# A change to a kernel

A Trainium2 kernel in raw Bass. Each change is traced through the code before it is run; then its result is given, and at the end why.

## The inputs

From the reference program:

~~~python
kernel_name = 'mk_gnn_ffn_d1_gnn_r8_6712c6'
~~~

The reference program's inputs, by name, type and shape:

~~~text
x: float32 [12500, 256]
src: int32 [200000]
dst: int32 [200000]
edge_weight: float32 [200000]
L0_gnn_W: float32 [256, 256]
L0_gnn_b: float32 [256]
L0_ffn_W_gat: float32 [256, 16]
L0_ffn_att_src: float32 [4, 4]
L0_ffn_att_dst: float32 [4, 4]
L0_ffn_b_gat: float32 [16]
L0_ffn_ln_gamma: float32 [16]
L0_ffn_ln_beta: float32 [16]
L0_ffn_W1: float32 [4, 256, 512]
L0_ffn_b1: float32 [4, 512]
L0_ffn_W2: float32 [4, 512, 256]
L0_ffn_b2: float32 [4, 256]
L0_ffn_edge_index: int32 [2, 131072]
~~~

## The kernel

This version passes the check below. Parts that the changes do not touch are left out, as marked.

~~~python
from contextlib import ExitStack
import concourse.bass as bass
from concourse import mybir
F32 = mybir.dt.float32
BF16 = mybir.dt.bfloat16
I32 = mybir.dt.int32
ALU = mybir.AluOpType
ACT = mybir.ActivationFunctionType
AX_X = mybir.AxisListType.X
ds = bass.ds
P = 128
NODES = 12500
FEAT = 256
TILES = -(-NODES // P)
# ... lines 15 to 17 left out
CH = 7
CHUNKS = TILES // CH
# ... lines 20 to 22 left out
GT = 4
GROUPS = -(-ETILES // GT)
# ... lines 25 to 27 left out
RING = 8
HALVES = FEAT // P
GEDGES = 131072
GCOLS = GEDGES // P
KEY_SHIFT = 14
KEY_TOP = 1 << 28
HCOLS = 32
HPIECES = GCOLS // HCOLS
HEADS, EXPERTS = 4, 4
HID = 2 * FEAT
HE = HEADS * EXPERTS
FB = HID // P
# ... lines 40 to 46 stand in the diff
SLOPE = 0.2
class Shared:
    pass
class Count:
    def __init__(self, eng, sem, start=0):
        self.eng, self.sem, self.n = eng, sem, start
    def inc(self, ins):
        self.n += 1
        return ins.then_inc(self.sem, 1)
    def done(self, ins):
        self.inc(ins)
        self.eng.wait_ge(self.sem, self.n)
def build(nc, x, src, dst, edge_weight, W, b, W_gat, att_src, att_dst, b_gat, gamma, beta,
# ... lines 60 to 66 left out
    m.row_dram = dram("row_dram", (NPAD, ROWF))
    m.adst_dram = dram("adst_dram", (NPAD, HEADS))
    m.adst_first = dram("adst_first", (GEDGES, HEADS))
    m.state_dram = dram("state_dram", (GEDGES, STATE))
    with ExitStack() as top:
        def sem(name):
            return top.enter_context(nc.semaphore(name))
# ... lines 74 to 78 left out
        m.eps = keep("eps", [P, 1])
# ... lines 80 to 84 left out
        m.last_pos = keep("last_pos", [P, TILES], I32)
        m.has_edges = keep("has_edges", [P, TILES])
        m.node_row = keep("node_row", [P, TILES, ROWF])
# ... lines 88 to 92 left out
            def sb(name, shape, dt=F32):
                return part1.enter_context(nc.sbuf_tensor(name, shape, dt))
# ... lines 95 to 105 left out
        m.w1 = keep("w1", [P, HALVES, EXPERTS, HID])
# ... lines 107 to 114 left out
def layernorm_and_plan(nc, sem, x, src, dst, ew, feats, m):
    with ExitStack() as ctx:
        def sb(name, shape, dt):
            return ctx.enter_context(nc.sbuf_tensor(name, shape, dt))
# ... lines 119 to 129 left out
        ge = sb("ge", [P, GROUPS], F32)
# ... lines 131 to 143 left out
        s_past = sem("a_past")
# ... lines 145 to 155 left out
        def _(sp):
# ... lines 157 to 164 left out
            def load(c, k):
                sp.dma_start(xin[:, k, :, :], x_tiles[:, ds(c * CH, CH), :]).then_inc(s_xin[k], 16)
            def store(c, k, n):
                sp.wait_ge(s_norm, n)
                sp.dma_start(f_tiles[:, ds(c * CH, CH), :], xout[:, k, :, :]).then_inc(s_out[k], 16)
# ... lines 170 to 175 left out
            for k in range(2):
# ... lines 177 to 180 left out
                else:
                    sp.dma_start(xin[:, k, 0:CH - 1, :], x_tiles[:, c * CH:FULL_TILES, :]).then_inc(s_xin[k], 16)
                    sp.wait_ge(s_clear, 1)
                    sp.dma_start(xin[0:LAST_ROWS, k, CH - 1, :], x[FULL_TILES * P:NODES, :]).then_inc(s_xin[k], 16)
            for k in range(2):
                store(CHUNKS - 2 + k, k, CHUNKS - 1 + k)
            for k in range(2):
                sp.wait_ge(s_out[k], 16 * (CHUNKS // 2))
        @block.gpsimd
        def _(pool):
# ... lines 191 to 197 left out
            pool.memset(m.eps[:], LN_EPS).then_inc(s_const, 1)
# ... lines 199 to 205 left out
            pool.affine_select(out=last_sel[:], in_=last_sel[:], compare_op=ALU.not_equal, fill=1.0,
                               base=1 - P, pattern=[[0, P]], channel_multiplier=1).then_inc(s_const, 1)
        @block.scalar
        def _(act):
            act.wait_ge(s_const, 1)
            with act.Fori(0, CHUNKS // 2) as i:
                for k in range(2):
                    act.wait_ge(s_var, i * 2 + (k + 1))
                    act.activation(rstd[:, k, :], mv[:, k, :, 1], ACT.Sqrt, bias=m.eps[:, 0:1]).then_inc(s_std, 1)
        @block.vector
        def _(v):
# ... lines 217 to 220 left out
            for n, t in enumerate((m.dst_t, m.src_t, m.ew_t)):
# ... lines 222 to 224 left out
                v.sem_inc(s_ev, 1)
# ... lines 226 to 244 left out
            v.sem_inc(s_ev, 1)
# ... lines 246 to 259 left out
            v.sem_inc(s_ev, 1)
            def normalise(i, k, last=False):
# ... lines 262 to 267 left out
                v.sem_inc(s_past, 1)
# ... lines 269 to 272 left out
                v.reciprocal(rstd[:, k, :], rstd[:, k, :]).then_inc(s_v, 1)
# ... lines 274 to 288 left out
            v.wait_ge(s_norm, CHUNKS - 2)
            v.memset(xin[:, 1, CH - 1, :], 0.0).then_inc(s_clear, 1)
            normalise(CHUNKS // 2 - 1, 1, last=True)
            v.wait_ge(s_norm, CHUNKS)
# ... lines 293 to 310 left out
def weighted_sums(nc, sem, feats, edge_index, x, W, b, W_gat, m):
    XS = 4
    with ExitStack() as ctx:
        def sb(name, shape, dt=F32):
            return ctx.enter_context(nc.sbuf_tensor(name, shape, dt))
        def pb(name, cols=512):
            return ctx.enter_context(nc.psum_tensor(name, [P, cols], F32))
        rows = sb("rows", [P, RING, GT, FEAT])
        idx = sb("idx", [P, 2, RING, GT], I32)
# ... lines 320 to 343 left out
        s_got = [sem(f"b_gathered{k}") for k in range(RING)]
        s_past = sem("b_past")
# ... lines 346 to 352 left out
        s_a = sem("b_scalar")
# ... lines 354 to 376 left out
        def _(sp):
# ... lines 378 to 382 left out
            with sp.Fori(1, full_rounds + 1) as i:
                for k in range(RING):
                    sp.wait_ge(s_got[k], i * (16 * GT))
                    sp.sem_inc(s_ready, 1)
            for k in range(left):
                sp.wait_ge(s_got[k], (full_rounds + 1) * 16 * GT)
                sp.sem_inc(s_ready, 1)
        @block.gpsimd
        def _(pool):
            def indices(i, half):
# ... lines 393 to 395 left out
                pool.sem_inc(s_past, 1)
            def gather(k, half):
                for j in range(GT):
                    pool.indirect_dma_start(rows[:, k, j, :], None, feats,
                                            bass.IndirectOffsetOnAxis(ap=idx[:, half, k, j:j + 1], axis=0)
                                            ).then_inc(s_got[k], 16)
            def refill(i, k, half):
                end = pool.value_load(m.group_end[0:1, ds(i * RING + (k - RING), 1)], min_val=1, max_val=STEPS)
                pool.wait_ge(s_mm, end)
                pool.sem_inc(s_past, 1)
# ... lines 406 to 417 left out
            c.inc(pool.affine_select(out=shift_dn[:], in_=shift_dn[:], compare_op=ALU.not_equal, fill=1.0,
                                     base=1, pattern=[[-1, P]], channel_multiplier=1))
# ... lines 420 to 433 left out
        def _(act):
# ... lines 435 to 440 left out
            def tile(j, r):
# ... lines 442 to 448 left out
                if not real or 2 <= j < TILES + 2:
                    n = j - 2
                    if not real or n >= 2:
                        act.wait_ge(s_x1o[par], j * 8 - (16 + 8 * par))
                        act.sem_inc(s_past, 1)
                    act.activation(x1[:, par, :], psX[:, 0:FEAT], ACT.Copy, accum_out=m.mean[:, ds(n, 1)]
                                   ).then_inc(s_a, 1)
                    act.wait_ge(s_a, j * 2 - 3)
                    act.sem_inc(s_past, 1)
                    act.mul(m.mean[:, ds(n, 1)], m.mean[:, ds(n, 1)], -1.0 / FEAT).then_inc(s_a, 1)
                    act.dma_start(m.x1_dram.rearrange("(t p) f -> t p f", p=P)[ds(n, 1), :, :].rearrange(
                        "t p f -> p (t f)"), x1[:, par, :]).then_inc(s_x1o[par], 16)
                    act.wait_ge(s_a, j * 2 - 2)
                    act.sem_inc(s_past, 1)
# ... lines 463 to 474 left out
            act.sem_inc(s_evac, 1)
# ... lines 476 to 550 left out
        def _(v):
            c = Count(v, s_s)
            def one_hots(s, r, first=False):
# ... lines 554 to 556 left out
                v.tensor_scalar(rel[:, r, :], m.dst_t[:, ds(g * GT, GT)], m.step_base[:, ds(s, 1)], None,
                                ALU.subtract).then_inc(s_rel, 1)
# ... lines 559 to 605 left out
            def sort_piece(n, buf):
# ... lines 607 to 617 left out
                if 9 <= n < PIECES - 1:
                    v.sem_inc(s_turn, 1)
                return buf
            def sort_end(buf):
# ... lines 622 to 629 left out
                v.sem_inc(s_turn, 1)
# ... lines 631 to 647 left out
def attention_terms(nc, sem, att_src, att_dst, m):
    with ExitStack() as ctx:
        def sb(name, shape, dt=F32):
            return ctx.enter_context(nc.sbuf_tensor(name, shape, dt))
# ... lines 652 to 672 left out
        def _(act):
            act.activation(std[:], m.rstd[:], ACT.Sqrt, bias=m.eps[:, 0:1], scale=1.0 / FEAT).then_inc(s_std, 1)
# ... lines 675 to 680 left out
        def _(v):
# ... lines 682 to 686 left out
            c.done(v.tensor_tensor(m.node_row[:, :, 0:HE], m.node_row[:, :, 0:HE],
                                   m.rstd[:, :, None].to_broadcast([P, TILES, HE]), ALU.mult))
            v.wait_ge(s_att, 32)
            for q, o in enumerate((m.node_row[:, :, HE:ROWF], m.node_dst[:])):
                c.done(v.tensor_tensor(prod[:, q, :, :], m.node_row[:, :, 0:HE],
                                       att[:, q:q + 1, :].to_broadcast([P, TILES, HE]), ALU.mult))
                c.done(v.tensor_reduce(o, prod[:, q, :, :].rearrange("p t (h e) -> p t h e", e=EXPERTS), AX_X,
                                       ALU.add))
                v.sem_inc(s_row, 1)
def late_experts(nc, sem, ctx, m, name, first, pairs):
    def sb(what, shape):
        return ctx.enter_context(nc.sbuf_tensor(f"{name}_{what}", shape, F32))
    def pb(what, shape):
        return ctx.enter_context(nc.psum_tensor(f"{name}_{what}", shape, F32))
    lane = Shared()
# ... lines 702 to 708 left out
    psY = pb("ps_y_turned", [P, HALVES, N2])
    s_x, s_yn, s_ty, s_yt = (sem(f"{name}_{w}") for w in ("x_loaded", "normed", "y_turned", "yt_ready"))
    s_l1 = sem(f"{name}_layer1")
    s_hid = sem(f"{name}_hidden_ready")
    s_l2 = sem(f"{name}_layer2")
# ... lines 714 to 720 stand in the diff
        def normalise(n):
            act.wait_ge(s_x, n * 16 + 16)
            act.sem_inc(s_past, 1)
            for t in range(2):
                q = act.activation(yn[:, t, :], xl[:, t, :], ACT.Identity,
                                   scale=m.rstd[:, ds((first + n) * 2 + t, 1)],
                                   bias=m.shift[:, ds((first + n) * 2 + t, 1)])
# ... lines 728 to 731 left out
        def hidden(e):
            n = u * EXPERTS + e
            for q in range(2):
# ... lines 735 to 737 left out
                for f in range(2):
                    t = act.activation(hid[:, e % 2, 2 * q + f, :], psL[(e % 2) * 2 + q][:, f, :], ACT.Gelu,
                                       bias=m.b1c[:, e, 2 * q + f:2 * q + f + 1])
                t.then_inc(s_hid, 1)
        def store(e):
# ... lines 743 to 747 left out
            act.dma_start(m.y_dram.rearrange("(t p) e f -> p t e f", p=P)[:, ds((first + u) * 2, 2), e, :],
                          yo[:, e % 2, :, :]).then_inc(s_st[e % 2], 16)
        if u is None:
            for s, start in ((s_hid, 4), (s_l2, 2), (s_yo, 2)):
                act.sem_inc(s, start)
            for s in s_st:
                act.sem_inc(s, 16)
# ... lines 755 to 757 left out
            return
        hidden(0)
        if more:
            load(u + 1)
        hidden(1)
# ... lines 763 to 775 stand in the diff
            for t in range(2):
                for h in range(HALVES):
                    q = pe.transpose(psY[:, h, t * P:(t + 1) * P], yn[:, t, h * P:(h + 1) * P], m.ident[:])
            q.then_inc(s_ty, 1)
        def layer1(e):
# ... lines 781 to 783 left out
            for q in range(2):
                pe.wait_ge(s_hid, n * 2 + (q + 1))
                for f in range(2):
                    for h in range(HALVES):
                        t = pe.matmul(psL[(e % 2) * 2 + q][:, f, :],
                                      m.w1[:, h, e, (2 * q + f) * P:(2 * q + f + 1) * P],
# ... lines 790 to 807 left out
        if more:
# ... lines 809 to 814 left out
    def scalar(act, start, stop):
        if start == 0:
            scalar_pair(act, None, True)
        if start < min(stop, pairs - 1):
            with act.Fori(start, min(stop, pairs - 1)) as u:
                scalar_pair(act, u, True)
        if stop == pairs:
            scalar_pair(act, pairs - 1, False)
    def tensor(pe, start, stop):
        if start == 0:
            tensor_pair(pe, None, True)
        if start < min(stop, pairs - 1):
            with pe.Fori(start, min(stop, pairs - 1)) as u:
                tensor_pair(pe, u, True)
        if stop == pairs:
            tensor_pair(pe, pairs - 1, False)
# ... lines 831 to 837 stand in the diff
        def sb(name, shape, dt):
            return ctx.enter_context(nc.sbuf_tensor(name, shape, dt))
        GB, SLOTS = 16, 4
        BATCHES = GCOLS // GB
        WEIGHT_LOADS = HALVES + FB + 2 * EXPERTS
        w1, w2, b1c, b2r = m.w1, m.w2, m.b1c, m.b2r
# ... lines 844 to 848 left out
        got = sb("got", [P, SLOTS, GB, STATE], F32)
        idx = sb("d_idx", [P, SLOTS, GB], I32)
        lo = sb("lo", [P, GCOLS], BF16)
        hi = sb("hi", [P, GCOLS], BF16)
        hot_lo = sb("hot_lo", [P, HCOLS, P], BF16)
        hot_hi = sb("hot_hi", [P, HCOLS, TILES], BF16)
        di = hot_lo[:].rearrange("p a b -> p (a b)").bitcast(I32)[:, 0:2 * GCOLS].rearrange("p (n j) -> p n j", n=2)
        iota_b = sb("iota_b", [P, P], BF16)
        zero_b = sb("zero_b", [P, P], BF16)
        before = sb("before", [P, P], F32)
# ... lines 859 to 861 left out
        sidx = sb("sidx", [P, 2, CH], I32)
        sdat = sb("sdat", [P, 2, CH, HEADS], F32)
# ... lines 864 to 873 left out
        s_got = [sem(f"d_gathered{k}") for k in range(SLOTS)]
        s_past = sem("d_past")
        s_mv = [sem(f"d_moved{k}") for k in range(SLOTS)]
        s_v, s_hh, s_hm = sem("d_count_vector"), sem("d_hot"), sem("d_hist")
# ... lines 878 to 881 left out
        def _(sp):
            sp.dma_start(di[:, 0, :], edge_index[1, :].rearrange("(p j) -> p j", p=P)).then_inc(s_ei, 16)
            for k in range(HALVES):
                sp.dma_start(w1[:, k, :, :], W1[:, k * P:(k + 1) * P, :].rearrange("e p n -> p e n")).then_inc(s_w, 16)
            for k in range(FB):
                sp.dma_start(w2[:, k, :, :], W2[:, k * P:(k + 1) * P, :].rearrange("e p n -> p e n")).then_inc(s_w, 16)
            for e in range(EXPERTS):
                sp.dma_start(b2r[:, e, :], b2[e:e + 1, :].to_broadcast([P, FEAT])).then_inc(s_w, 16)
# ... lines 890 to 892 left out
            def move(i, k):
                sp.wait_ge(s_got[k], i * (16 * GB) + 16 * GB)
                sp.dma_start(m.states[:, ds(i * (SLOTS * GB) + k * GB, GB), :], got[:, k, :, :]
                             ).then_inc(s_mv[k], 16)
# ... lines 897 to 899 left out
            for k in range(SLOTS):
                sp.wait_ge(s_mv[k], 16 * (BATCHES // SLOTS))
        @block.gpsimd
        def _(pool):
# ... lines 904 to 912 left out
            def batch(i, k, first=False):
                if not first:
                    pool.wait_ge(s_mv[k], i * 16)
                pool.tensor_copy(idx[:, k, :], m.src_sorted[:, ds(i * (SLOTS * GB) + k * GB, GB)]
                                 ).then_inc(s_pi, 1)
                pool.wait_ge(s_pi, i * SLOTS + (k + 1))
                pool.sem_inc(s_past, 1)
                for j in range(GB):
                    pool.indirect_dma_start(got[:, k, j, 0:ROWF], None, m.row_dram,
                                            bass.IndirectOffsetOnAxis(ap=idx[:, k, j:j + 1], axis=0)
                                            ).then_inc(s_got[k], 16)
# ... lines 924 to 929 left out
            def spread(i, k, first=False):
                if not first:
                    pool.wait_ge(s_sc[k], i * (16 * CH))
                pool.tensor_copy(sidx[:, k, :], m.first_pos[:, ds((i * 2 + k) * CH, CH)])
                pool.tensor_copy(sdat[:, k, :, :], m.node_dst[:, ds((i * 2 + k) * CH, CH), :]).then_inc(s_sd, 1)
                pool.wait_ge(s_sd, i * 2 + (k + 1))
                pool.sem_inc(s_past, 1)
# ... lines 937 to 945 left out
            for k in range(2):
                pool.wait_ge(s_sc[k], 16 * CH * (CHUNKS // 2))
        @block.scalar
        def _(act):
# ... lines 950 to 953 left out
            def hidden(n, e, first=False):
                for q in range(2):
# ... lines 956 to 958 left out
                    for f in range(2):
                        t = act.activation(hid[:, e % 2, 2 * q + f, :], psL[(e % 2) * 2 + q][:, f, :], ACT.Gelu,
                                           bias=b1c[:, e, 2 * q + f:2 * q + f + 1])
# ... lines 962 to 966 left out
            def pair(i, k, first=False, last=False):
                for e in range(EXPERTS):
                    hidden(i * EXPERTS + e, e, first=first and e < 2)
                    if e == 0 and not last:
                        load(i + 2, k)
                    if e >= 1:
                        store(i * EXPERTS + (e - 1), e - 1, i)
                    elif not first:
                        store(i * EXPERTS - 1, EXPERTS - 1, i - 1)
# ... lines 976 to 988 left out
        def _(pe):
# ... lines 990 to 1021 left out
            def pair(i, k, first=False):
                for e in range(EXPERTS):
                    if e == 2 and not (isinstance(i, int) and i == EARLY_PAIRS - 1):
                        turn(i + 1)
                    layer1(i, k, i * EXPERTS + e, e, first=first and e < 2)
                    if e >= 1:
                        layer2(i * EXPERTS + (e - 1), e - 1, first=first and e < 3)
                    elif not first:
                        layer2(i * EXPERTS - 1, EXPERTS - 1)
            def count(q):
                pe.wait_ge(s_hh, q + 1)
                for j in range(HCOLS):
                    t = pe.matmul(psC[:, 0:TILES], hot_lo[:, j, :], hot_hi[:, j, :], start=False, stop=False)
                t.then_inc(s_hm, 1)
            turn(0)
            pair(0, 0, first=True)
            with pe.Fori(0, HLOOP) as u:
                for k in range(2):
                    count(u * 2 + k)
                    pair(u * 2 + (k + 1), (k + 1) % 2)
# ... lines 1042 to 1045 left out
            with pe.Fori(HLOOP, (EARLY_PAIRS - 1) // 2 - 1) as u:
                for k in range(2):
                    pair(u * 2 + (k + 1), (k + 1) % 2)
            pair(EARLY_PAIRS - 2, 1)
            pair(EARLY_PAIRS - 1, 0)
            layer2(EARLY_PAIRS * EXPERTS - 1, EXPERTS - 1)
        @block.vector
        def _(v):
            c = Count(v, s_v)
            v.wait_ge(s_ei, 16)
            c.done(v.tensor_scalar(di[:, 1, :], di[:, 0, :], P - 1, None, ALU.bitwise_and))
            c.done(v.tensor_copy(lo[:], di[:, 1, :]))
            c.done(v.tensor_scalar(di[:, 1, :], di[:, 0, :], 7, None, ALU.arith_shift_right))
# ... lines 1059 to 1072 stand in the diff
                    v.wait_ge(s_st[e], i * 16)
                v.tensor_tensor(yo[:, e, :, :], psO[e % 2][:], b2r[:, e:e + 1, :].to_broadcast([P, 2, FEAT]),
                                ALU.add).then_inc(s_yo, 1)
            def normalise(i, k):
                v.wait_ge(s_x[k], (i // 2) * 16 + 16 if isinstance(i, int) else i * 8 + (16 - 8 * k))
                if not isinstance(i, int) or i >= 1:
                    v.wait_ge(s_ty, i)
                for t in range(2):
                    o = v.tensor_scalar(yn[:, t, :], xd[:, k, t, :], m.mean[:, ds(i * 2 + t, 1)],
                                        m.rstd[:, ds(i * 2 + t, 1)], ALU.subtract, ALU.mult)
                o.then_inc(s_yn, 1)
# ... lines 1084 to 1090 stand in the diff
                for e in range(EXPERTS):
                    if e == 3 and between:
                        between()
# ... lines 1094 to 1099 stand in the diff
                v.sem_inc(s_cnt, 1)
                v.wait_ge(s_hm, HPIECES + 2)
                c.done(v.tensor_copy(tot[:], psC[:, P:P + TILES]))
                c.done(v.tensor_tensor_scan(pos[:, 0, :], m.ones[:, 0:TILES], tot[:], 0.0, ALU.mult, ALU.add))
                c.done(v.tensor_tensor(pos[:, 0, :], pos[:, 0, :], tot[:], ALU.subtract))
                c.done(v.tensor_tensor(pos[:, 0, :], pos[:, 0, :], psC[:, 2 * P:2 * P + TILES], ALU.add))
                c.inc(v.tensor_scalar(m.has_edges[:], cnt[:], 0.5, None, ALU.is_gt))
                c.done(v.tensor_tensor(pos[:, 1, :], pos[:, 0, :], cnt[:], ALU.add))
                c.done(v.tensor_scalar(cnt[:], m.has_edges[:], -4.0 * GEDGES, 4.0 * GEDGES, ALU.mult, ALU.add))
                c.inc(v.tensor_tensor(m.first_pos[:], pos[:, 0, :], cnt[:], ALU.add))
                c.done(v.scalar_tensor_tensor(m.last_pos[:], pos[:, 1, :], -1.0, cnt[:], ALU.add, ALU.add))
# ... lines 1111 to 1124 stand in the diff
                    pair(u * 2 + (k + 1), 1 - k)
            pair(EARLY_PAIRS - 2, 1)
            pair(EARLY_PAIRS - 1, 0)
def segment_softmax(nc, sem, m):
    with ExitStack() as ctx:
        def sb(name, shape, dt=F32):
            return ctx.enter_context(nc.sbuf_tensor(name, shape, dt))
# ... lines 1132 to 1136 left out
        tail = sb("tail", [P, 2, ROWF])
        tail_t = sb("tail_t", [ROWF, 2, P])
        carried = sb("carried", [ROWF, P + 1])
        cin = sb("cin", [P, 2, ROWF])
# ... lines 1141 to 1143 left out
        lane = late_experts(nc, sem, ctx, m, "scan", EARLY_PAIRS, SCAN_PAIRS)
        s_ad, s_af = sem("e_adst"), sem("e_adst_first")
        s_v, s_t, s_a, s_ask, s_go = sem("e_vector"), sem("e_turned"), sem("e_scalar"), sem("e_ask_pe"), sem("e_ask_act")
# ... lines 1147 to 1149 left out
        mx = states[:, :, ROWF:STATE]
# ... lines 1151 to 1163 left out
        def _(act):
            lane.scalar(act, 0, 2)
            act.wait_ge(s_go, 1)
            act.activation(decay[:], decay[:], ACT.Exp).then_inc(s_a, 1)
            act.activation(by_head(states[:, :, HE:ROWF]), e[:], ACT.Exp).then_inc(s_a, 1)
            act.wait_ge(s_go, 2)
            act.activation(tail[:, 1, 0:HEADS], tail[:, 1, 0:HEADS], ACT.Exp).then_inc(s_a, 1)
            lane.scalar(act, 2, SCAN_PAIRS)
            lane.wait_stored(act, SCAN_PAIRS)
        @block.tensor
        def _(pe):
            lane.tensor(pe, 0, 1)
            for n, w in enumerate((HEADS, ROWF)):
                pe.wait_ge(s_ask, 2 * n + 1)
                for k in range(2):
                    t = pe.transpose(psT[0:w, k * P:(k + 1) * P], tail[:, k, 0:w], m.ident[:])
                t.then_inc(s_t, 1)
                pe.wait_ge(s_ask, 2 * n + 2)
                pe.transpose(psB[:, 0:w], carried[0:w, 0:P], m.ident[0:w, 0:w]).then_inc(s_t, 1)
                if n == 0:
                    lane.tensor(pe, 1, 4)
            lane.tensor(pe, 4, SCAN_PAIRS)
        @block.vector
        def _(v):
            c = Count(v, s_v)
            def carry(n, w, start, op0, op1):
                v.sem_inc(s_ask, 1)
                v.wait_ge(s_t, 2 * n + 1)
                c.done(v.tensor_copy(tail_t[0:w, :, :], psT[0:w, 0:2 * P].rearrange("p (k n) -> p k n", k=2)))
                c.inc(v.memset(carried[0:w, 0:1], start))
                c.done(v.tensor_tensor_scan(carried[0:w, 1:P + 1], tail_t[0:w, 1, :], tail_t[0:w, 0, :], start,
                                            op0, op1))
                v.sem_inc(s_ask, 1)
# ... lines 1197 to 1203 left out
            for h in range(HEADS):
                c.inc(v.tensor_tensor_scan(adst[:, :, h], m.seg_keep[:], adst[:, :, h], 0.0, ALU.mult, ALU.add))
            c.inc(v.tensor_scalar(limit, m.seg_keep[:], 2 * BIG, -BIG, ALU.mult, ALU.add))
            v.wait_ge(s_v, c.n)
            c.done(v.tensor_tensor(e[:], by_head(states[:, :, HE:ROWF]), by_head(adst), ALU.add))
# ... lines 1209 to 1229 left out
            v.sem_inc(s_go, 1)
            v.sem_inc(s_go, 1)
            v.wait_ge(s_a, 1)
            c.inc(v.tensor_tensor(decay[:], decay[:], m.seg_keep[:, None, :].to_broadcast([P, HEADS, GCOLS]),
                                  ALU.mult))
            v.wait_ge(s_a, 2)
# ... lines 1236 to 1238 left out
            head = [ch // EXPERTS if ch < HE else ch - HE for ch in range(ROWF)]
            for q in range(ROWF // HEADS):
                for k in range(HEADS):
                    ch = q * HEADS + k
                    c.inc(v.tensor_tensor_scan(e[:, k, :], decay[:, head[ch], :], states[:, :, ch], 0.0,
                                               ALU.mult, ALU.add))
                v.wait_ge(s_v, c.n)
                c.done(v.tensor_copy(tail[:, 0, q * HEADS:(q + 1) * HEADS], e[:, :, GCOLS - 1]))
            v.wait_ge(s_a, 3)
            c.done(v.tensor_scalar(cin[:, 1, 0:HEADS], tail[:, 1, 0:HEADS], whole[:, 0:1], None, ALU.mult))
            c.inc(v.tensor_copy(tail[:, 1, 0:HE].rearrange("p (h x) -> p h x", x=EXPERTS),
                                cin[:, 1, 0:HEADS][:, :, None].to_broadcast([P, HEADS, EXPERTS])))
            c.done(v.tensor_copy(tail[:, 1, HE:ROWF], cin[:, 1, 0:HEADS]))
            carry(1, ROWF, 0.0, ALU.mult, ALU.add)
            for ch in range(ROWF):
                c.inc(v.tensor_tensor_scan(states[:, :, ch], decay[:, head[ch], :], states[:, :, ch],
                                           cin[:, 1, ch:ch + 1], ALU.mult, ALU.add))
            v.wait_ge(s_v, c.n)
            v.sem_inc(s_fin, 1)
def combine(nc, sem, b_gat, gamma, beta, out, m):
    with ExitStack() as ctx:
        def sb(name, shape, dt=F32):
            return ctx.enter_context(nc.sbuf_tensor(name, shape, dt))
        T = TILES
# ... lines 1263 to 1270 stand in the diff
        top_ = sb("top_", [P, T, HEADS])
        w1 = sb("f_w1", [P, T, HEADS])
        w0 = sb("f_w0", [P, T, HEADS])
        den = sb("den", [P, T, HEADS])
        num = sb("num", [P, T, HE])
        tmp = sb("f_tmp", [P, T, HE])
        vec = sb("vec", [P, 3, HE])
        one = sb("one", [P, 4, T])
        sc = sb("sc", [P, T, EXPERTS])
        rank = sb("rank", [P, T, EXPERTS])
        ge = sb("f_ge", [P, T, EXPERTS])
        ys = sb("ys", [P, SLOTS, 2, EXPERTS, FEAT])
        xs = sb("xs", [P, SLOTS, 2, FEAT])
        LATE = EARLY_PAIRS + SCAN_PAIRS
# ... lines 1285 to 1293 stand in the diff
        s_g, s_sum, s_done = sem("f_gates"), sem("f_summing"), sem("f_pair_done")
        y_t = m.y_dram.rearrange("(t p) e f -> p t e f", p=P)
        x1_t = m.x1_dram.rearrange("(t p) f -> p t f", p=P)
        out_t = out[0:FULL_TILES * P, :].rearrange("(t p) f -> p t f", p=P)
        block = ctx.enter_context(nc.Block())
        @block.sync
        def _(sp):
            for n, a in enumerate((b_gat, gamma, beta)):
                sp.dma_start(vec[:, n, :], a.rearrange("(o c) -> o c", o=1).to_broadcast([P, HE])).then_inc(s_c, 16)
            def load(i, k):
                sp.dma_start(ys[:, k, :, :, :], y_t[:, ds(i * (2 * SLOTS) + 2 * k, 2), :, :]).then_inc(s_in[k], 16)
                sp.dma_start(xs[:, k, :, :], x1_t[:, ds(i * (2 * SLOTS) + 2 * k, 2), :]).then_inc(s_in[k], 16)
            for k in range(SLOTS):
                load(0, k)
            with sp.Fori(1, ROUNDS - 1) as i:
                for k in range(SLOTS):
                    sp.wait_ge(s_out[k], i * 16)
                    load(i, k)
            for k in range(SLOTS):
                sp.wait_ge(s_out[k], (ROUNDS - 1) * 16)
                late = PAIRS - SLOTS + k - LATE
                if late >= 0:
                    lane.wait_stored(sp, late + 1)
                load(ROUNDS - 1, k)
        @block.gpsimd
# ... lines 1319 to 1347 stand in the diff
            with pool.Fori(0, ROUNDS - 1) as i:
                for k in range(SLOTS):
                    store(i, k)
            for k in range(SLOTS - 1):
                store(ROUNDS - 1, k)
            k = SLOTS - 1
            pool.wait_ge(s_done, PAIRS)
            pool.dma_start(out_t[:, T - 2, :], xs[:, k, 0, :]).then_inc(s_out[k], 16)
            pool.dma_start(out[FULL_TILES * P:NODES, :], xs[0:LAST_ROWS, k, 1, :]).then_inc(s_out[k], 16)
            for k in range(SLOTS):
# ... lines 1358 to 1440 stand in the diff
                        q = v.scalar_tensor_tensor(xs[:, k, t, :], ys[:, k, t, e, :],
                                                   sc[:, ds(i * (2 * SLOTS) + (2 * k + t), 1), e],
                                                   xs[:, k, t, :], ALU.mult, ALU.add)
                    if e < EXPERTS - 1:
# ... lines 1445 to 1453 stand in the diff
def kernel(**inputs):
    import numpy as _np
    import concourse.bacc as _bacc
    from concourse import mybir as _mybir
    from concourse.bass_utils import run_bass_kernel_spmd as _run
# ... lines 1459 to 1468 left out
~~~

## The check

Each version is built for the chip and then run in the instruction-level simulator with its race detector on. The run must end, and the outputs must be finite and agree with the reference within bounds. A version can fail by a data race, a semaphore race, a deadlock, NaN or inf, wrong values, a read of memory that it has not written, or a refusal by the build. The simulator fills memory that was never written with NaN and refuses most reads of bytes that still belong to an earlier tile. The race detector takes semaphore waits and drains, with what follows from them, as order. Queue order serves between TensorE's matmuls and transposes, except in the row-tile case below; on another engine it does not order a compute instruction's write after an earlier compute instruction's read, whatever the distance. It also counts as data races, when nothing orders them, two engines on one PSUM bank and 32-partition quadrant, reads included; two matmuls from different row tiles of one tiling mode into one bank and quadrant; and two Pool instructions in which different Q7 cores both read or both write the same 16 partitions, the cores being counted from each operand's start partition. A wait on an engine's compute instruction covers its earlier compute instructions. Most reads of SBUF or PSUM bytes last written under another tensor's name are refused, padding included.

## Change 1, to the kernel above

~~~diff
--- before.py
+++ after.py
@@ -40,7 +40,7 @@
 PAIRS = TILES // 2
 N2 = 2 * P
 EARLY_PAIRS = 39
-SCAN_PAIRS = 5
+SCAN_PAIRS = 4
 ROWF = HE + HEADS
 STATE = HE + 2 * HEADS
 BIG = 1.5e38
@@ -714,7 +714,7 @@
     s_yo = sem(f"{name}_out_ready")
     s_st = [sem(f"{name}_stored{k}") for k in range(2)]
     s_past = sem(f"{name}_past")
-    def scalar_pair(act, u, more):
+    def scalar_pair(act, u, more, between=()):
         def load(n):
             act.dma_start(xl[:], m.x1_dram.rearrange("(t p) f -> p t f", p=P)[:, ds((first + n) * 2, 2), :]
                           ).then_inc(s_x, 16)
@@ -763,13 +763,19 @@
         if more:
             normalise(u + 1)
         store(0)
+        if between:
+            between[0]()
         hidden(2)
         store(1)
         if more:
             out_of_psum(u + 1)
+        if between:
+            between[1]()
         hidden(3)
         store(2)
         store(3)
+        if between:
+            between[2]()
     def tensor_pair(pe, u, more):
         def turn(n):
             pe.wait_ge(s_yn, n + 1)
@@ -831,7 +837,7 @@
     def wait_stored(eng, n):
         for s in s_st:
             eng.wait_ge(s, 32 * n + 16)
-    lane.scalar, lane.tensor, lane.wait_stored = scalar, tensor, wait_stored
+    lane.scalar, lane.scalar_pair, lane.tensor, lane.wait_stored = scalar, scalar_pair, tensor, wait_stored
     return lane
 def gather_and_experts(nc, sem, W1, b1, W2, b2, edge_index, m):
     with ExitStack() as ctx:
@@ -1059,14 +1065,15 @@
             c.done(v.tensor_copy(hi[:], di[:, 1, :]))
             v.wait_ge(s_pc, 5)
             v.wait_ge(s_w, 16 * WEIGHT_LOADS)
-            def hots(q, first=False):
-                if not first:
+            def hots(q, n):
+                part, wide, t = ((lo, P, hot_lo), (hi, TILES, hot_hi))[n]
+                if n == 0 and not (isinstance(q, int) and q == 0):
                     v.wait_ge(s_hm, q)
-                for part, wide, t in ((lo, P, hot_lo), (hi, TILES, hot_hi)):
-                    o = v.tensor_tensor(t[:], iota_b[:, None, 0:wide].to_broadcast([P, HCOLS, wide]),
-                                        part[:, ds(q * HCOLS, HCOLS)][:, :, None].to_broadcast([P, HCOLS, wide]),
-                                        ALU.is_equal)
-                o.then_inc(s_hh, 1)
+                o = v.tensor_tensor(t[:], iota_b[:, None, 0:wide].to_broadcast([P, HCOLS, wide]),
+                                    part[:, ds(q * HCOLS, HCOLS)][:, :, None].to_broadcast([P, HCOLS, wide]),
+                                    ALU.is_equal)
+                if n == 1:
+                    o.then_inc(s_hh, 1)
             def outs(n, e, i, first=False):
                 v.wait_ge(s_l2, n + 1)
                 if not first:
@@ -1084,7 +1091,7 @@
             def out_of_psum(i, k):
                 v.wait_ge(s_ty, i + 1)
                 v.tensor_copy(yt[:, k, :, :], psY[:]).then_inc(s_yt, 1)
-            def pair(i, k, first=False, between=None):
+            def pair(i, k, first=False, between=None, count=False):
                 more = not (isinstance(i, int) and i == EARLY_PAIRS - 1)
                 if more:
                     normalise(i + 1, 1 - k)
@@ -1094,6 +1101,8 @@
                     outs(i * EXPERTS + e, e, i, first=first)
                     if e == 1 and more:
                         out_of_psum(i + 1, 1 - k)
+                    if count and e < 2:
+                        hots(i, e)
             def positions():
                 v.wait_ge(s_hm, HPIECES + 1)
                 c.done(v.tensor_copy(cnt[:], psC[:, 0:TILES]))
@@ -1111,14 +1120,11 @@
                 v.sem_inc(s_pos, 1)
             normalise(0, 0)
             out_of_psum(0, 0)
-            hots(0, first=True)
-            pair(0, 0, first=True)
+            pair(0, 0, first=True, count=True)
             with v.Fori(0, HLOOP - 1) as u:
                 for k in range(2):
-                    hots(u * 2 + (k + 1))
-                    pair(u * 2 + (k + 1), 1 - k)
-            hots(HPIECES - 1)
-            pair(HPIECES - 1, 1)
+                    pair(u * 2 + (k + 1), 1 - k, count=True)
+            pair(HPIECES - 1, 1, count=True)
             pair(HPIECES, 0, between=positions)
             with v.Fori(HLOOP, (EARLY_PAIRS - 1) // 2 - 1) as u:
                 for k in range(2):
@@ -1263,8 +1269,10 @@
         SLOTS = 7
         ROUNDS = PAIRS // SLOTS
         assert PAIRS % SLOTS == 0
-        got = sb("f_got", [P, 2, CH, STATE])
-        idx = sb("f_idx", [P, 2, CH], I32)
+        PART = [0, 3 * 2 * SLOTS, T]
+        GOT = 4
+        got = sb("f_got", [P, GOT, CH, STATE])
+        idx = sb("f_idx", [P, GOT, CH], I32)
         ns = sb("ns", [P, T, STATE])
         mxm = sb("mxm", [P, T, HEADS])
         e0 = sb("e0", [P, T, HEADS])
@@ -1285,9 +1293,9 @@
         lane = late_experts(nc, sem, ctx, m, "last", LATE, PAIRS - LATE)
         assert LATE >= PAIRS - SLOTS
         s_c, s_i = sem("f_const"), sem("f_idx_ready")
-        s_got = [sem("f_gathered0"), sem("f_gathered1")]
+        s_got = [sem(f"f_gathered{k}") for k in range(GOT)]
         s_past = sem("f_past")
-        s_ns, s_mv = sem("f_states_ready"), sem("f_moved")
+        s_mv = sem("f_moved")
         s_v, s_go, s_a = sem("f_vector"), sem("f_ask_act"), sem("f_act")
         s_in = [sem(f"f_loaded{k}") for k in range(SLOTS)]
         s_out = [sem(f"f_stored{k}") for k in range(SLOTS)]
@@ -1319,29 +1327,24 @@
         def _(pool):
             pool.memset(got[:], 0.0).then_inc(s_i, 1)
             pool.wait_ge(s_i, 1)
-            def fetch(i, k):
-                pool.tensor_copy(idx[:, k, :], m.last_pos[:, ds((i * 2 + k) * CH, CH)]).then_inc(s_i, 1)
-                pool.wait_ge(s_i, i * 2 + (k + 2))
+            def fetch(c, k):
+                pool.tensor_copy(idx[:, k, :], m.last_pos[:, ds(c * CH, CH)]).then_inc(s_i, 1)
+                pool.wait_ge(s_i, c + 2)
                 pool.sem_inc(s_past, 1)
                 for j in range(CH):
                     pool.indirect_dma_start(got[:, k, j, :], None, m.state_dram,
                                             bass.IndirectOffsetOnAxis(ap=idx[:, k, j:j + 1], axis=0),
                                             bounds_check=GEDGES - 1, oob_is_err=False).then_inc(s_got[k], 16)
-            def move(i, k):
-                pool.wait_ge(s_got[k], i * (16 * CH) + 16 * CH)
-                pool.tensor_copy(ns[:, ds((i * 2 + k) * CH, CH), :], got[:, k, :, :]).then_inc(s_mv, 1)
-                pool.wait_ge(s_mv, i * 2 + (k + 1))
-                pool.sem_inc(s_past, 1)
-            fetch(0, 0)
-            with pool.Fori(0, CHUNKS // 2 - 1) as i:
-                fetch(i, 1)
-                move(i, 0)
-                fetch(i + 1, 0)
-                move(i, 1)
-            fetch(CHUNKS // 2 - 1, 1)
-            move(CHUNKS // 2 - 1, 0)
-            move(CHUNKS // 2 - 1, 1)
-            pool.sem_inc(s_ns, 1)
+            def move(c, k):
+                pool.wait_ge(s_got[k], (c // GOT + 1) * (16 * CH))
+                pool.tensor_copy(ns[:, c * CH:(c + 1) * CH, :], got[:, k, :, :]).then_inc(s_mv, 1)
+            for c in range(CHUNKS + 2):
+                if c < CHUNKS:
+                    if c >= GOT:
+                        pool.wait_ge(s_mv, c - GOT + 1)
+                    fetch(c, c % GOT)
+                if c >= 2:
+                    move(c - 2, (c - 2) % GOT)
             def store(i, k):
                 pool.wait_ge(s_done, i * SLOTS + (k + 1))
                 pool.dma_start(out_t[:, ds(i * (2 * SLOTS) + 2 * k, 2), :], xs[:, k, :, :]).then_inc(s_out[k], 16)
@@ -1358,83 +1361,96 @@
                 pool.wait_ge(s_out[k], 16 * (ROUNDS + (k == SLOTS - 1)))
         @block.scalar
         def _(act):
-            lane.scalar(act, 0, 3)
-            act.wait_ge(s_go, 1)
-            act.activation(w1[:], w1[:], ACT.Exp).then_inc(s_a, 1)
-            act.activation(w0[:], w0[:], ACT.Exp).then_inc(s_a, 1)
-            act.wait_ge(s_go, 2)
-            act.activation(one[:, 1, :], one[:, 1, :], ACT.Sqrt, bias=m.eps[:, 0:1]).then_inc(s_a, 1)
-            act.wait_ge(s_go, 3)
-            act.activation(ge[:], ge[:], ACT.Exp).then_inc(s_a, 1)
-            lane.scalar(act, 3, PAIRS - LATE)
-            lane.wait_stored(act, PAIRS - LATE)
+            def weights(n):
+                a, b = PART[n], PART[n + 1]
+                act.wait_ge(s_go, 3 * n + 1)
+                act.activation(w1[:, a:b, :], w1[:, a:b, :], ACT.Exp).then_inc(s_a, 1)
+                act.activation(w0[:, a:b, :], w0[:, a:b, :], ACT.Exp).then_inc(s_a, 1)
+            def deviation(n):
+                a, b = PART[n], PART[n + 1]
+                act.wait_ge(s_go, 3 * n + 2)
+                act.activation(one[:, 1, a:b], one[:, 1, a:b], ACT.Sqrt, bias=m.eps[:, 0:1]).then_inc(s_a, 1)
+            def gate(n):
+                a, b = PART[n], PART[n + 1]
+                act.wait_ge(s_go, 3 * n + 3)
+                act.activation(ge[:, a:b, :], ge[:, a:b, :], ACT.Exp).then_inc(s_a, 1)
+            between = [[lambda f=f, n=n: f(n) for f in (weights, deviation, gate)] for n in range(2)]
+            first, second, pairs = 1, 3, PAIRS - LATE
+            lane.scalar(act, 0, first)
+            lane.scalar_pair(act, first, True, between[0])
+            lane.scalar(act, first + 1, second)
+            lane.scalar_pair(act, second, True, between[1])
+            lane.scalar(act, second + 1, pairs)
+            lane.wait_stored(act, pairs)
         @block.tensor
         def _(pe):
             lane.tensor(pe, 0, PAIRS - LATE)
         @block.vector
         def _(v):
             c = Count(v, s_v)
-            heads4 = lambda a: a[:, :, :, None].to_broadcast([P, T, HEADS, EXPERTS])
             wide = lambda a: a.rearrange("p t (h x) -> p t h x", x=EXPERTS)
-            per16 = lambda a: a[:, :, None].to_broadcast([P, T, HE])
-            row = lambda n: vec[:, n:n + 1, :].to_broadcast([P, T, HE])
-            has4 = m.has_edges[:, :, None].to_broadcast([P, T, HEADS])
             c.done(v.tensor_tensor(e0[:], m.node_row[:, :, HE:ROWF], m.node_dst[:], ALU.add))
             c.done(v.scalar_tensor_tensor(e0[:], e0[:], SLOPE, e0[:], ALU.mult, ALU.max))
             c.done(v.tensor_scalar(one[:, 0, :], m.has_edges[:], BIG, -BIG, ALU.mult, ALU.add))
-            v.wait_ge(s_ns, 1)
-            c.done(v.tensor_tensor(mxm[:], ns[:, :, ROWF:STATE], has4, ALU.mult))
-            c.done(v.tensor_tensor(mxm[:], mxm[:], one[:, 0, :][:, :, None].to_broadcast([P, T, HEADS]), ALU.add))
-            c.done(v.tensor_tensor(top_[:], mxm[:], e0[:], ALU.max))
-            c.inc(v.tensor_tensor(w1[:], mxm[:], top_[:], ALU.subtract))
-            c.done(v.tensor_tensor(w0[:], e0[:], top_[:], ALU.subtract))
-            v.sem_inc(s_go, 1)
-            v.wait_ge(s_a, 2)
-            c.done(v.tensor_tensor(w1[:], w1[:], has4, ALU.mult))
-            c.inc(v.tensor_tensor(wide(num[:]), wide(ns[:, :, 0:HE]), heads4(w1[:]), ALU.mult))
-            c.inc(v.tensor_tensor(wide(tmp[:]), wide(m.node_row[:, :, 0:HE]), heads4(w0[:]), ALU.mult))
-            c.done(v.tensor_tensor(den[:], ns[:, :, HE:ROWF], w1[:], ALU.mult))
-            c.inc(v.tensor_tensor(num[:], num[:], tmp[:], ALU.add))
-            c.done(v.tensor_tensor(den[:], den[:], w0[:], ALU.add))
-            c.done(v.tensor_scalar(den[:], den[:], 1e-16, None, ALU.add))
-            c.done(v.reciprocal(den[:], den[:]))
-            c.done(v.tensor_tensor(wide(num[:]), wide(num[:]), heads4(den[:]), ALU.mult))
-            v.wait_ge(s_c, 48)
-            c.done(v.tensor_tensor(num[:], num[:], row(0), ALU.add))
-            c.done(v.tensor_reduce(one[:, 0, :], num[:], AX_X, ALU.add))
-            c.done(v.tensor_scalar(one[:, 0, :], one[:, 0, :], 1.0 / HE, None, ALU.mult))
-            c.done(v.tensor_tensor(num[:], num[:], per16(one[:, 0, :]), ALU.subtract))
-            c.done(v.tensor_tensor(tmp[:], num[:], num[:], ALU.mult))
-            c.done(v.tensor_reduce(one[:, 1, :], tmp[:], AX_X, ALU.add))
-            c.done(v.tensor_scalar(one[:, 1, :], one[:, 1, :], 1.0 / HE, None, ALU.mult))
-            v.sem_inc(s_go, 1)
-            v.wait_ge(s_a, 3)
-            c.done(v.reciprocal(one[:, 1, :], one[:, 1, :]))
-            c.done(v.tensor_tensor(num[:], num[:], per16(one[:, 1, :]), ALU.mult))
-            c.done(v.tensor_tensor(num[:], num[:], row(1), ALU.mult))
-            c.done(v.tensor_tensor(num[:], num[:], row(2), ALU.add))
-            c.done(v.tensor_reduce(sc[:], num[:].rearrange("p t (h x) -> p t x h", x=EXPERTS), AX_X, ALU.add))
-            c.done(v.tensor_scalar(sc[:], sc[:], 1.0 / HEADS, None, ALU.mult))
-            c.done(v.memset(rank[:], 0.0))
-            for a in range(EXPERTS - 1):
-                n = EXPERTS - 1 - a
-                c.done(v.tensor_tensor(ge[:, :, 0:n], sc[:, :, a:a + 1].to_broadcast([P, T, n]), sc[:, :, a + 1:EXPERTS],
-                                       ALU.is_ge))
-                c.inc(v.tensor_reduce(one[:, 2, :], ge[:, :, 0:n], AX_X, ALU.add))
-                c.done(v.tensor_tensor(rank[:, :, a + 1:EXPERTS], rank[:, :, a + 1:EXPERTS], ge[:, :, 0:n], ALU.add))
-                c.done(v.tensor_scalar(one[:, 2, :], one[:, 2, :], -1.0, float(n), ALU.mult, ALU.add))
-                c.done(v.tensor_tensor(rank[:, :, a], rank[:, :, a], one[:, 2, :], ALU.add))
-            c.done(v.tensor_scalar(rank[:], rank[:], 1.5, None, ALU.is_lt))
-            c.done(v.tensor_reduce(one[:, 3, :], sc[:], AX_X, ALU.max))
-            c.done(v.tensor_tensor(ge[:], sc[:], one[:, 3, :][:, :, None].to_broadcast([P, T, EXPERTS]), ALU.subtract))
-            v.sem_inc(s_go, 1)
-            v.wait_ge(s_a, 4)
-            c.done(v.tensor_tensor(ge[:], ge[:], rank[:], ALU.mult))
-            c.done(v.tensor_reduce(one[:, 3, :], ge[:], AX_X, ALU.add))
-            c.done(v.reciprocal(one[:, 3, :], one[:, 3, :]))
-            c.done(v.tensor_tensor(sc[:], ge[:], one[:, 3, :][:, :, None].to_broadcast([P, T, EXPERTS]), ALU.mult))
-            base = c.n
-            def pair(i, k):
+            def gates(part):
+                a, b = PART[part], PART[part + 1]
+                n4 = [P, b - a, HEADS]
+                heads4 = lambda q: q[:, :, :, None].to_broadcast(n4 + [EXPERTS])
+                per16 = lambda q: q[:, :, None].to_broadcast([P, b - a, HE])
+                row = lambda n: vec[:, n:n + 1, :].to_broadcast([P, b - a, HE])
+                has4 = m.has_edges[:, a:b, None].to_broadcast(n4)
+                v.wait_ge(s_mv, b // CH)
+                c.done(v.tensor_tensor(mxm[:, a:b, :], ns[:, a:b, ROWF:STATE], has4, ALU.mult))
+                c.done(v.tensor_tensor(mxm[:, a:b, :], mxm[:, a:b, :], one[:, 0, a:b][:, :, None].to_broadcast([P, b - a, HEADS]), ALU.add))
+                c.done(v.tensor_tensor(top_[:, a:b, :], mxm[:, a:b, :], e0[:, a:b, :], ALU.max))
+                c.inc(v.tensor_tensor(w1[:, a:b, :], mxm[:, a:b, :], top_[:, a:b, :], ALU.subtract))
+                c.done(v.tensor_tensor(w0[:, a:b, :], e0[:, a:b, :], top_[:, a:b, :], ALU.subtract))
+                v.sem_inc(s_go, 1)
+                v.wait_ge(s_a, 4 * part + 2)
+                c.done(v.tensor_tensor(w1[:, a:b, :], w1[:, a:b, :], has4, ALU.mult))
+                c.inc(v.tensor_tensor(wide(num[:, a:b, :]), wide(ns[:, a:b, 0:HE]), heads4(w1[:, a:b, :]), ALU.mult))
+                c.inc(v.tensor_tensor(wide(tmp[:, a:b, :]), wide(m.node_row[:, a:b, 0:HE]), heads4(w0[:, a:b, :]), ALU.mult))
+                c.done(v.tensor_tensor(den[:, a:b, :], ns[:, a:b, HE:ROWF], w1[:, a:b, :], ALU.mult))
+                c.inc(v.tensor_tensor(num[:, a:b, :], num[:, a:b, :], tmp[:, a:b, :], ALU.add))
+                c.done(v.tensor_tensor(den[:, a:b, :], den[:, a:b, :], w0[:, a:b, :], ALU.add))
+                c.done(v.tensor_scalar(den[:, a:b, :], den[:, a:b, :], 1e-16, None, ALU.add))
+                c.done(v.reciprocal(den[:, a:b, :], den[:, a:b, :]))
+                c.done(v.tensor_tensor(wide(num[:, a:b, :]), wide(num[:, a:b, :]), heads4(den[:, a:b, :]), ALU.mult))
+                v.wait_ge(s_c, 48)
+                c.done(v.tensor_tensor(num[:, a:b, :], num[:, a:b, :], row(0), ALU.add))
+                c.done(v.tensor_reduce(one[:, 0, a:b], num[:, a:b, :], AX_X, ALU.add))
+                c.done(v.tensor_scalar(one[:, 0, a:b], one[:, 0, a:b], 1.0 / HE, None, ALU.mult))
+                c.done(v.tensor_tensor(num[:, a:b, :], num[:, a:b, :], per16(one[:, 0, a:b]), ALU.subtract))
+                c.done(v.tensor_tensor(tmp[:, a:b, :], num[:, a:b, :], num[:, a:b, :], ALU.mult))
+                c.done(v.tensor_reduce(one[:, 1, a:b], tmp[:, a:b, :], AX_X, ALU.add))
+                c.done(v.tensor_scalar(one[:, 1, a:b], one[:, 1, a:b], 1.0 / HE, None, ALU.mult))
+                v.sem_inc(s_go, 1)
+                v.wait_ge(s_a, 4 * part + 3)
+                c.done(v.reciprocal(one[:, 1, a:b], one[:, 1, a:b]))
+                c.done(v.tensor_tensor(num[:, a:b, :], num[:, a:b, :], per16(one[:, 1, a:b]), ALU.mult))
+                c.done(v.tensor_tensor(num[:, a:b, :], num[:, a:b, :], row(1), ALU.mult))
+                c.done(v.tensor_tensor(num[:, a:b, :], num[:, a:b, :], row(2), ALU.add))
+                c.done(v.tensor_reduce(sc[:, a:b, :], num[:, a:b, :].rearrange("p t (h x) -> p t x h", x=EXPERTS), AX_X, ALU.add))
+                c.done(v.tensor_scalar(sc[:, a:b, :], sc[:, a:b, :], 1.0 / HEADS, None, ALU.mult))
+                c.done(v.memset(rank[:, a:b, :], 0.0))
+                for x in range(EXPERTS - 1):
+                    n = EXPERTS - 1 - x
+                    c.done(v.tensor_tensor(ge[:, a:b, 0:n], sc[:, a:b, x:x + 1].to_broadcast([P, b - a, n]), sc[:, a:b, x + 1:EXPERTS],
+                                           ALU.is_ge))
+                    c.inc(v.tensor_reduce(one[:, 2, a:b], ge[:, a:b, 0:n], AX_X, ALU.add))
+                    c.done(v.tensor_tensor(rank[:, a:b, x + 1:EXPERTS], rank[:, a:b, x + 1:EXPERTS], ge[:, a:b, 0:n], ALU.add))
+                    c.done(v.tensor_scalar(one[:, 2, a:b], one[:, 2, a:b], -1.0, float(n), ALU.mult, ALU.add))
+                    c.done(v.tensor_tensor(rank[:, a:b, x], rank[:, a:b, x], one[:, 2, a:b], ALU.add))
+                c.done(v.tensor_scalar(rank[:, a:b, :], rank[:, a:b, :], 1.5, None, ALU.is_lt))
+                c.done(v.tensor_reduce(one[:, 3, a:b], sc[:, a:b, :], AX_X, ALU.max))
+                c.done(v.tensor_tensor(ge[:, a:b, :], sc[:, a:b, :], one[:, 3, a:b][:, :, None].to_broadcast([P, b - a, EXPERTS]), ALU.subtract))
+                v.sem_inc(s_go, 1)
+                v.wait_ge(s_a, 4 * part + 4)
+                c.done(v.tensor_tensor(ge[:, a:b, :], ge[:, a:b, :], rank[:, a:b, :], ALU.mult))
+                c.done(v.tensor_reduce(one[:, 3, a:b], ge[:, a:b, :], AX_X, ALU.add))
+                c.done(v.reciprocal(one[:, 3, a:b], one[:, 3, a:b]))
+                c.done(v.tensor_tensor(sc[:, a:b, :], ge[:, a:b, :], one[:, 3, a:b][:, :, None].to_broadcast([P, b - a, EXPERTS]), ALU.mult))
+            def pair(i, k, base):
                 v.wait_ge(s_in[k], i * 32 + 32)
                 for e in range(EXPERTS):
                     for t in range(2):
@@ -1445,9 +1461,14 @@
                         q.then_inc(s_v, 1)
                         v.wait_ge(s_v, (i * SLOTS + k) * (EXPERTS - 1) + (base + e + 1))
                 q.then_inc(s_done, 1)
-            with v.Fori(0, ROUNDS) as i:
-                for k in range(SLOTS):
-                    pair(i, k)
+            for part in range(2):
+                gates(part)
+                first, stop = PART[part] // (2 * SLOTS), PART[part + 1] // (2 * SLOTS)
+                base = c.n
+                c.n += (stop - first) * SLOTS * (EXPERTS - 1)
+                with v.Fori(first, stop) as i:
+                    for k in range(SLOTS):
+                        pair(i, k, base - first * SLOTS * (EXPERTS - 1))
 _INS = ["x", "src", "dst", "edge_weight", "L0_gnn_W", "L0_gnn_b", "L0_ffn_W_gat", "L0_ffn_att_src",
         "L0_ffn_att_dst", "L0_ffn_b_gat", "L0_ffn_ln_gamma", "L0_ffn_ln_beta", "L0_ffn_W1", "L0_ffn_b1",
         "L0_ffn_W2", "L0_ffn_b2", "L0_ffn_edge_index"]
~~~

### Trace

1. The diff in order.
- `SCAN_PAIRS` goes from 5 to 4. It sets the pair count of the "scan" lane, and `LATE`, which becomes 43.
- `scalar_pair` takes `between` callbacks and is exported on `lane`.
- `hots` is split into a `hot_lo` half and a `hot_hi` half, called inside DVE `pair` after `outs` 0 and 1. It touches `s_hm` and `s_hh`.
- `combine`: `got` and `idx` get four slots, `s_got` has four semaphores, and `s_ns` is replaced by waits on `s_mv`.
- Pool fetch and move are unrolled over 14 chunks.
- ACT runs its gate functions inside pairs 1 and 3 of the "last" lane.
- DVE runs `gates(0)` on tiles 0..41, then rounds 0..2, then `gates(1)` on tiles 42..97, then rounds 3..6.

2. Constants: TILES = ceil(12500/128) = 98, CHUNKS = 14, PAIRS = 49, LATE = 39+4 = 43, and the last lane has 6 pairs. `assert LATE >= PAIRS - SLOTS` is 43 >= 42, which holds. `PART` is [0, 42, 98]. Both 42 and 56 divide by 14, giving rounds 0..2 and 3..6.

3. `hots`. Does the split deadlock PE against DVE? PE runs `pair(0)`, then `count(0)` waits `s_hh` 1. DVE raises it in its pair 0 after `outs` 1, which needs layer2(1). PE issues that in its pair 0, before `count(0)`. Middle, q = 5: `hots(5, 0)` waits `s_hm` 5, given by `count(4)`, which PE issues before its pair 5. The last, q = 31, is `pair(HPIECES - 1, 1, count=True)`. The `s_hm` wait at n = 0 also covers `hot_hi`, because it comes earlier on the same engine. The first `hot_lo` write overlays `di`, whose last reader was closed by `c.done(v.tensor_copy(hi[:]...` . No fault here.

4. Pool in `combine`. `fetch(c)` waits `s_i` at c+2: one memset plus c+1 copies, exact. For c = 4, `pool.wait_ge(s_mv, 1)` covers move(0), which itself waited for `s_got[0]` at 112. So neither `idx` slot 0 nor `got` slot 0 is in use. For c = 13, slot 1: wait `s_mv` 10, i.e. move(9), also slot 1. `move(13)` waits (3+1)·112 = 448 on slot 1, which has chunks 1, 5, 9 and 13, four fetches. DVE waits `b // CH` = 6, then 14, matching tiles 0..41 and 0..97.

5. ACT in `combine`. `lane.scalar(act, 0, 1)` gives None and pair 0. Then come pair 1, pair 2, pair 3, then 4 in the loop and 5 last. Each runs once. `s_a` gets four per part, and the DVE waits 4·part+2, +3, +4 agree; `s_go` is 3 per part. Could ACT, stuck in pair 3 on `s_go` 4, block DVE rounds 0..2? Those need y pairs 0..20, stored in the early phase, and only the last SP round waits on this lane. No cycle.

6. DVE counts. For part 1, `base` is reduced by 3·21, so round 3, k = 0 waits 63 + base − 63 + e + 1, continuing exactly. `one[:, 0, a:b]` of part 1 is not touched by part 0. Pair 42 in the last round has late = −1, and is the scan lane's pair 3, stored under `lane.wait_stored(act, SCAN_PAIRS)`. Closed.

7. Now the consumers of `SCAN_PAIRS` outside the diff. ACT in `segment_softmax`: `lane.scalar(act, 0, 2)` runs None, 0, 1. Then `lane.scalar(act, 2, SCAN_PAIRS)` with stop 4 loops over 2 only and runs pair 3 through `if stop == pairs`. Pair 3 runs once on ACT.

8. PE: `lane.tensor(pe, 0, 1)` runs None and 0. `lane.tensor(pe, 1, 4)`: `min(stop, pairs - 1)` = 3, so the loop runs 1 and 2. Then `stop == pairs` is 4 == 4, so `tensor_pair(pe, 3, False)` runs. Later comes `lane.tensor(pe, 4, SCAN_PAIRS)`, i.e. (4, 4): start is not 0 and 4 < 3 is false, but `stop == pairs` is true again. PE runs `tensor_pair(pe, 3, False)` a second time. With 5 pairs, (1, 4) stopped before the last and (4, 5) ran pair 4 once.

9. Does the repeat hang? `layer1` waits `pe.wait_ge(s_hid, n * 2 + (q + 1))` with n = 12..15, thresholds 25..32. ACT seeds 4 and adds 2 per expert, reaching 36. These were already met. Its layer2 waits are left out, but the first pass of pair 3 used the same thresholds, so all are met. No hang.

10. Is the repeat ordered after ACT's reads? Layer2 of expert 3 in the first pass needs `hid` of expert 15, so ACT's `psL` reads are over. The output bank is different: ACT issues `hidden(3)`, `store(2)`, `store(3)`, and the stores read layer2's PSUM result. `s_yo` is seeded with 2, so two output buffers lag: the layer2 threshold for expert 15 covers at most the output of expert 13. The repeated layer2 for expert 12 asks for less still. It writes the buffer of parity 0, which `store(2)` (expert 14) reads on ACT.

11. Can another wait order them? Between the passes PE waits `s_ask` 3 and 4, raised by DVE in `carry(1)`. DVE before that waits `s_a` 3, which ACT raises before `lane.scalar(act, 2, SCAN_PAIRS)`, hence before pairs 2 and 3. Nothing links ACT's last outputs to PE's second pass. The same holds for experts 15 and 13 in the other buffer. The Trainium skill's PSUM page says two engines on one bank and quadrant are not arbitrated and must be guarded by semaphore. If PE came early the value would be wrong too; when ACT is already done, only the ordering is missing.

12. Extra `s_l1` and `s_l2` increments come from the same engine in order, after the legitimate ones, so they give ACT no different meeting increment. The layer2 body is not printed; the seed of `s_yo` and the shared thresholds carry step 10.

13. Weighing: the `combine` rewrite, the `hots` split and the callbacks close. The forecast failure is the second run of scan pair 3 on PE, whose layer2 writes to PSUM are unordered with ACT's reads for experts 14 and 15. That should be reported as a data race, ahead of any wrong value. The remaining doubt is the unseen layer2 wait and how the detector joins already-met waits.

Verdict before the run: it fails with a data race (chance of passing: 9 in 100).

### Result

The version failed with a data race.

~~~text
PsumBankConflict: PSUM bank conflict (core 0): PE WRITE(scan_ps_expert0) and the earlier Activation READ(scan_ps_expert0) both use PSUM bank 5, partitions 0-31, and nothing orders them: the earlier instruction is Activation instruction #1935 and engine PE is only synchronized with Activation instructions through #1934.
Prior Instruction I-22788 : ACT TensorCopy wait:S[scan_stored0]>=128 out=[dt.float32@scan_expert_out_set:[[1024, 128], [1, 512]]] in=[dt.float32@scan_ps_expert0_set:[[512, 128], [1, 512]]]  update:S[scan_out_ready]++1
Current Instruction I-23189 :  PE Matmult wait:S[scan_out_ready]>=13 out=[dt.float32@scan_ps_expert0_set:[[512, 128], [1, 256]]] in=[dt.float32@b2r_set:[[1024, 1], [1, 256]], dt.float32@ones_set:[[128, 1], [1, 128]]] start_tensor_calc=True stop_tensor_calc=False tile_size=(32, 128) tile_position=(0, 0) 
~~~

## Trying a fix

Step 8 found this fault. The PE write at `scan_out_ready` >= 13 fits the repeated layer2 of expert 12, and the ACT read at `scan_stored0` >= 128 fits the store of expert 14. The boundary 4 must become 3, so that pair 3 runs once, after `carry(1)`.

~~~diff
--- before.py
+++ after.py
@@ -1188,6 +1188,6 @@
                 pe.transpose(psB[:, 0:w], carried[0:w, 0:P], m.ident[0:w, 0:w]).then_inc(s_t, 1)
                 if n == 0:
-                    lane.tensor(pe, 1, 4)
-            lane.tensor(pe, 4, SCAN_PAIRS)
+                    lane.tensor(pe, 1, SCAN_PAIRS - 1)
+            lane.tensor(pe, SCAN_PAIRS - 1, SCAN_PAIRS)
         @block.vector
         def _(v):
~~~

The calls now run None and 0, then 1 and 2, then 3, so PE matches ACT's four pairs and no layer2 is left over. Pair 3 now follows the second carry. That carry needs `s_a` 3, which ACT raises before its pair 2, so no wait cycle arises. The main doubt is a second fault in the large `combine` rewrite, whose printed counts agree. Chance of passing: 87 in 100.

The patched version passed the check.

The pass confirms that emitting pair 3 once on PE clears the check; it was not run on a chip. The patch cures the fault, since the repeated matmuls are gone. It gives up issuing pair 3 before the second carry. The cause's "must become 3" is too strong: by the printed lines, keeping (1, 4) and deleting the second call would also run pair 3 once.

## Why change 1 failed

Two engines on one PSUM bank and quadrant need a semaphore between them. The check applies this rule, and the PSUM page of the Trainium skill gives its reason: the hardware does not arbitrate. A wait that was already met before a repeat orders nothing newer.

Before the change, 5 pairs protected these lines: (1, 4) stopped short of the last pair and (4, 5) ran it once. A chip is exposed to a collision, or to the repeated matmuls for expert 12 overwriting expert 14's output before it is read (not run).

The trace in hindsight. Step 8 decided it, and steps 10 and 11 name the exact pair of accesses. Those steps hold.

Steps 9, 10 and 12 rested on the left-out layer2 body. The message settles the part that matters: the repeated matmul's wait and how far PE's order reaches into ACT's instructions. The last ordered one is likely the last Gelu of `hidden(3)`. This also settles the doubt about already-met waits, which did not order the pair. The message does not name the conflict of step 11 in the other buffer; the patched version removes it with the same repeat.

To carry over. When a constant that bounds a split sequence of calls changes, compare the literals at every caller with its new value, and count on each engine how often the last item is emitted. If a repeat's waits are already met, ask what still orders its PSUM writes after the other engine's last reads.
